# A change to a kernel

A Trainium2 kernel in raw Bass. Each change is traced through the code before it is run; then its result is given, and at the end why.

## The inputs

From the reference program:

~~~python
kernel_name = 'mk_prb_d2_jaxref_r8_49ae02'
~~~

The reference program's inputs, by name, type and shape:

~~~text
L0_attn_x: float32 [32, 256, 128]
L0_attn_W_qkv: float32 [128, 384]
L0_attn_b_qkv: float32 [384]
L0_attn_W_out: float32 [128, 128]
L0_attn_b_out: float32 [128]
L0_attn_rel_emb_k: float32 [129, 8]
L0_attn_rel_emb_v: float32 [129, 8]
L0_ffn_Wg: float32 [16, 128]
L0_ffn_We_gate: float32 [16, 64, 128]
L0_ffn_We_up: float32 [16, 64, 128]
L0_ffn_We_down: float32 [16, 128, 64]
L0_ffn_Ws_gate: float32 [256, 128]
L0_ffn_Ws_up: float32 [256, 128]
L0_ffn_Ws_down: float32 [128, 256]
L0_ffn_Wsg: float32 [1, 128]
L1_attn_q_w: float32 [128, 128]
L1_attn_k_w: float32 [128, 128]
L1_attn_v_w: float32 [128, 128]
L1_attn_o_w: float32 [128, 128]
L1_ffn_router_w: float32 [16, 128]
L1_ffn_router_b: float32 [16]
L1_ffn_w1: float32 [16, 128, 512]
L1_ffn_b1: float32 [16, 512]
L1_ffn_w2: float32 [16, 512, 128]
L1_ffn_b2: float32 [16, 128]
~~~

## The kernel

This version passes the check below. Parts that the changes do not touch are left out, as marked.

~~~python
import math
from contextlib import ExitStack
import numpy as np
import concourse.bass as bass
from concourse import mybir
from concourse.alu_op_type import AluOpType as ALU
F32 = mybir.dt.float32
BF16 = mybir.dt.bfloat16
F32R = mybir.dt.float32r
I32 = mybir.dt.int32
U32 = mybir.dt.uint32
ACT = mybir.ActivationFunctionType
AX = mybir.AxisListType
P = 128
S = 256
D = 128
H = 16
C = 8
# ... lines 19 to 29 left out
CONSTS = {"ident": P, "iota": E, "dump": 8, "distance": S, "head_scale": 4, "mask_rel": 4, "pick_head": 4 * 4 * 32}
# ... lines 31 to 36 left out
SLOPES = np.asarray([(2.0 ** (-8.0 / H)) ** (i + 1) for i in range(H)], np.float32)
def program(nc, io, nb, cap):
# ... lines 39 to 43 left out
    with ctx:
# ... lines 45 to 53 left out
        rel_v_ext = nc.dram_tensor("rel_v_ext", (NU, C), F32).ap()
# ... lines 55 to 71 left out
        ident = cview["ident"]
# ... lines 73 to 78 left out
        rel_v = sb("rel_v", [P, (S + P) * C])
        key_bias = sb("key_bias", [P, 2])
        q_bias = sb("q_bias", [P, 4])
        with ExitStack() as pa:
# ... lines 83 to 95 left out
            M_ps = bank_a("ffn_front")
# ... lines 97 to 162 left out
            def _(sp):
# ... lines 164 to 177 left out
                sp.dma_start(rel_v_ext[0:lo, :], ev[0:1, :].to_broadcast((lo, C))).then_inc(ext_sem, 16)
                sp.dma_start(rel_v_ext[lo + n:NU, :], ev[n - 1:n, :].to_broadcast((lo, C))).then_inc(ext_sem, 16)
                sp.dma_start(tri_f[:, :], io["tri"]).then_inc(tri_in, 16)
                for half in range(2):
                    sp.dma_start(rel_k[half * D // 2:(half + 1) * D // 2, :],
                                 bass.AP(tensor=ek.tensor, offset=0, ap=[[0, H // 2], [n, C], [1, n]])).then_inc(rel_k_in, 16)
# ... lines 184 to 199 left out
                for p in range(NP):
# ... lines 201 to 206 left out
                    if p == 0:
                        sp.wait_ge(ext_sem, 48)
                        sp.dma_start(rel_v[:, :], bass.AP(tensor=rel_v_ext.tensor, offset=0, ap=[[C, P], [1, (S + P) * C]])).then_inc(rel_v_in, 16)
# ... lines 210 to 221 left out
            def _(pool):
                pool.wait_ge(rows_in, 16)
                for c in range(FIRST, NK * NP):
# ... lines 225 to 232 left out
                    if new is not None:
                        pool.wait_ge(xn_done, new + 1)
                        here = residual[:, TP * new:TP * (new + 1), :]
                        pool.tensor_tensor(here, here, rview["bout"].unsqueeze(1).to_broadcast((P, TP, D)), ALU.add).then_inc(bout_added, 1)
# ... lines 237 to 247 left out
            def _(act):
                for c in range(FIRST, NK * NP):
# ... lines 250 to 256 left out
                    if new is not None:
# ... lines 258 to 261 left out
                        act.copy(xnT[new % 2][:, :], M_ps[:, :]).then_inc(xnT_moved, 1)
# ... lines 263 to 275 left out
                    if new is not None:
# ... lines 277 to 279 left out
                        act.copy(gatesT[:, :], M_ps[0:NG, :]).then_inc(gatesT_moved, 1)
            @block.vector
            def _(dve):
                links = [0]
                def link(ins):
                    links[0] += 1
                    ins.then_inc(chain, 1)
                    dve.wait_ge(chain, links[0])
# ... lines 288 to 312 left out
                def largest(p):
                    dve.wait_ge(routed, p + 1)
                    dve.tensor_copy(logit[:, :, :], M_ps[:, 0:TP * NG].rearrange("p (t e) -> p t e", e=NG)).then_inc(logits_moved, 1)
# ... lines 316 to 324 left out
                def one_hot(p):
                    if p == 0:
                        dve.wait_ge(consts_in, 16)
                    for k in range(2):
                        ins = dve.tensor_tensor(oh[:, :, k, :], cview["iota"].unsqueeze(1).to_broadcast((P, TP, E)),
                                                idx[:, :, k:k + 1].to_broadcast((P, TP, E)), ALU.is_equal)
                    link(ins)
                def gate_values(p):
# ... lines 333 to 338 left out
                    link(dve.tensor_tensor(oh[:, :, :, :], oh[:, :, :, :],
                                           gk[:, :, :].unsqueeze(3).to_broadcast((P, TP, 2, E)), ALU.mult))
# ... lines 341 to 345 left out
                def tables():
# ... lines 347 to 353 left out
                    dve.tensor_tensor(q_bias[:, :], cview["head_scale"], wview["bq"].to_broadcast((P, 4)), ALU.mult)
                    dve.tensor_tensor(rel_tab[:, 0, 0:R], far[1].to_broadcast((P, R)), far[0].to_broadcast((P, R)), ALU.subtract)
                    dve.tensor_tensor(rel_tab[:, 0, R:3 * R], rel_k[:, 0:2 * R], far[0].to_broadcast((P, 2 * R)), ALU.subtract)
                    dve.tensor_tensor(rel_tab[:, 1, 0:2 * R + 1], rel_k[:, :], far[1].to_broadcast((P, 2 * R + 1)), ALU.subtract)
                    dve.tensor_tensor(rel_tab[:, 1, 2 * R + 1:3 * R], far[0].to_broadcast((P, R - 1)),
                                      far[1].to_broadcast((P, R - 1)), ALU.subtract).then_inc(prepared, 1)
# ... lines 360 to 410 left out
            def _(pe):
                def front(c):
                    p = front_pair(c, 8)
                    if p is not None:
# ... lines 415 to 419 left out
                        for i in range(TP):
                            ins = pe.transpose(M_ps[:, i * P:(i + 1) * P], xn[:, i, :], ident)
                        ins.then_inc(turned, 1)
                    p = front_pair(c, 9)
                    if p is not None:
# ... lines 425 to 427 left out
                        for i in range(TP):
                            ins = pe.matmul(M_ps[:, i * NG:(i + 1) * NG], xnT[p % 2][:, i * P:(i + 1) * P], wview["wrouter0"],
# ... lines 430 to 432 left out
                    if p is not None:
                        pe.wait_ge(gates_done, p + 1)
                        pe.wait_ge(logits_moved, p + 1)
                        for i in range(TP):
                            ins = pe.transpose(M_ps[0:NG, i * P:(i + 1) * P], gates[:, i, :], ident)
# ... lines 438 to 469 left out
        alibi = sb("alibi", [P, H, S])
        alibi_built = sem("alibi_built")
        LATE = 4
        with ExitStack() as pm:
            def sm(name, shape, dt=F32):
                return pm.enter_context(nc.sbuf_tensor(name, shape, dt))
            def bank_m(name, n=1):
                return pm.enter_context(nc.psum_tensor(name, [P, 512 * n], F32))
            def semm(name):
                return pm.enter_context(nc.semaphore(name + "_m"))
            TP = 4
            UB = 8
            NU0 = UB * nb
            NB0 = nb + LATE
            NUL = UB * NB0
            LEAD = 4
            S_ps = bank_m("scores0", 4)
            PT_ps = bank_m("probsT0")
            O_ps = bank_m("values0")
            RV_ps = bank_m("relative_values0")
            M_ps = bank_m("projected0")
            xt = [sm(f"xt0_{i}", [P, S]) for i in range(2)]
            q_of = [sm(f"q0_heads{i}", [P, 4, S]) for i in range(2)]
            k_of = [sm(f"k0_sides{i}", [P, 2, S]) for i in range(2)]
            v_of = [sm(f"v0_heads{i}", [P, KT, 4, D]) for i in range(2)]
            rel_s = [sm(f"rel_s{i}", [P, 4, 3 * R]) for i in range(2)]
            bias = [[sm(f"rel_bias{qt}_{i}", [P, 4, S]) for i in range(3)] for qt in range(2)]
            neg = [sm(f"neg_scores0_{i}", [P, 4, S]) for i in range(2)]
            low = [sm(f"low0_{i}", [P, 4]) for i in range(3)]
            probs = [sm(f"probs0_{i}", [P, 4, S]) for i in range(3)]
            probsT = sm("probsT0_s", [P, 2, 4, KT, 4, P])
            ctx_s = sm("ctx_s", [P, S])
# ... lines 502 to 508 stand in the diff
            xn2 = [sm(f"xn2_{i}", [P, TP, D]) for i in range(2)]
            xn2T = sm("xn2T", [P, TP * P])
            stats = sm("stats1", [P, TP, 6])
            mv = sm("mv1", [P, TP, 2])
            nw = sm("nw1", [P, 4, TP])
            logit = sm("logit1", [P, TP, E])
            m8 = sm("m8_1", [P, TP, 8])
            i8 = sm("i8_1", [P, TP, 8], U32)
            idx = sm("idx1", [P, TP, 2])
            gap = sm("gap1", [P, TP])
            ex = sm("ex1", [P, TP])
            den = sm("den1", [P, TP])
            gk = sm("gk1", [P, TP, 2])
            gk2 = sm("gk2", [P, TP, 2])
            oh = sm("oh1", [P, TP, 2, E])
            chosen = sm("chosen", [P, TP, E], BF16)
            counts = sm("counts", [P, E])
            before = sm("before", [P, TP + 1, E])
            pos = sm("pos", [P, TP, E])
            posk = sm("posk", [P, TP, 2, E])
            pk = sm("pk", [P, TP, 2])
            kept = sm("kept", [P, TP, 2])
            slot = sm("slot", [P, TP, 2])
            sk = sm("sk", [P, TP, 2])
            dumpk = sm("dumpk", [P, TP, 2])
            dump_at = sm("dump_at", [P, TP, 2])
            scat_f = sm("scat_f", [P, TP, 2])
            scat = sm("scat", [P, TP, 2], U32)
            xt_in = [semm(f"xt_in{i}") for i in range(2)]
            zeros_set = semm("zeros_set")
# ... lines 539 to 544 left out
            bias_in = [[semm(f"bias_in{qt}_{i}") for i in range(3)] for qt in range(2)]
# ... lines 546 to 556 left out
            inverted = semm("inverse_sums_ready")
# ... lines 558 to 571 left out
            def bias_reads(u):
                qt, i = u % UB // 4, u % 4
                return sum(1 for v in range(u + 1) if v % UB // 4 == qt and v % 4 % 3 == i % 3)
# ... lines 575 to 663 left out
            def _(pool):
                for qt in range(2):
                    for i in range(3):
                        pool.memset(bias[qt][i][:, :, :], 0.0).then_inc(bias_zeroed, 1)
# ... lines 668 to 687 left out
                for b in range(nb + 5):
                    if b + 1 < NB0:
                        query_heads(b + 1)
                    if b == 2:
                        for h in range(H):
# ... lines 693 to 704 left out
            def _(act):
                def move(name, b):
                    if name == "q":
# ... lines 708 to 710 left out
                        act.copy(q_raw[:, :], M_ps[:, 0:S]).then_inc(spare_free, 1)
                    if name == "k":
                        act.wait_ge(spare_full, job_no[name, b])
                        if b < nb:
                            for i in range(2):
                                ins = act.activation(k_of[b % 2][:, i, :], M_ps[:, 0:S], ACT.Identity, bias=key_bias[:, i:i + 1])
                        else:
                            ins = act.copy(k_of[b % 2][:, 0, :], M_ps[:, 0:S])
                        ins.then_inc(spare_free, 1)
                    if name == "xn2T":
# ... lines 721 to 723 left out
                        act.copy(xn2T[:, :], M_ps[:, :]).then_inc(spare_free, 1)
                def exps(s, j):
                    act.wait_ge(lowest, 4 * s + j + 1)
                    w = width(s)
                    act.activation(probs[s % 3][:, j, 0:w], neg[s % 2][:, j, 0:w], ACT.Exp, bias=low[s % 3][:, j:j + 1], scale=-1.0,
                                   accum_out=sums[s // UB % 2][:, s % UB // 4, j, s % 4:s % 4 + 1]).then_inc(exped, 1)
                for s in STEPS:
                    u = s - 2
                    if 0 <= s < NUL:
                        if s >= 3:
                            act.wait_ge(turned, halves_turned(s - 2))
                        if s % UB == 0 and s >= 2 * UB:
                            act.wait_ge(inverted, s // UB - 1)
# ... lines 737 to 757 left out
            def _(dve):
                links = [0]
                def link(ins):
                    links[0] += 1
                    ins.then_inc(chain, 1)
                    dve.wait_ge(chain, links[0])
# ... lines 764 to 786 left out
                def top_two(p):
                    n = job_no["router1", p]
                    dve.wait_ge(spare_full, n)
                    dve.tensor_tensor(logit[:, :, :], M_ps[:, 0:TP * E].rearrange("p (t e) -> p t e", e=E),
                                      rview["brouter1"].unsqueeze(1).to_broadcast((P, TP, E)), ALU.add).then_inc(spare_free, 1)
# ... lines 792 to 800 left out
                    for k in range(2):
                        ins = dve.tensor_tensor(oh[:, :, k, :], cview["iota"].unsqueeze(1).to_broadcast((P, TP, E)),
                                                idx[:, :, k:k + 1].to_broadcast((P, TP, E)), ALU.is_equal)
                    link(ins)
                    dve.tensor_tensor(chosen[:, :, :], oh[:, :, 0, :], oh[:, :, 1, :], ALU.add).then_inc(chosen_done, 1)
                def top_softmax(p):
                    dve.wait_ge(ex_done, p + 1)
                    link(dve.tensor_scalar(den[:, :], ex[:, :], 1.0, None, ALU.add))
                    link(dve.reciprocal(gk[:, :, 0], den[:, :]))
                    link(dve.tensor_tensor(gk[:, :, 1], gk[:, :, 0], ex[:, :], ALU.mult))
                def slots(p):
                    n = job_no["prefix", p]
                    dve.wait_ge(spare_full, n)
                    dve.tensor_copy(before[:, :, :], M_ps[:, 0:(TP + 1) * E].rearrange("p (t e) -> p t e", e=E)).then_inc(spare_free, 1)
                    dve.wait_ge(spare_free, n)
                    link(dve.tensor_tensor(pos[:, :, :], before[:, 0:TP, :], counts[:, :].unsqueeze(1).to_broadcast((P, TP, E)), ALU.add))
                    dve.tensor_tensor(counts[:, :], counts[:, :], before[:, TP, :], ALU.add)
                    link(dve.tensor_tensor(posk[:, :, :, :], oh[:, :, :, :], pos[:, :, :].unsqueeze(2).to_broadcast((P, TP, 2, E)), ALU.mult))
# ... lines 819 to 828 left out
                def slot_weights(p):
# ... lines 830 to 832 left out
                    link(dve.reciprocal(den[:, :], den[:, :]))
                    link(dve.tensor_tensor(slot_w[:, TP * p:TP * (p + 1), :], gk2[:, :, :],
                                           den[:, :].unsqueeze(2).to_broadcast((P, TP, 2)), ALU.mult))
# ... lines 836 to 838 left out
                for s in STEPS:
                    if 0 <= s < NUL:
                        w = width(s)
                        dve.wait_ge(scored, s + LEAD)
                        if s < NU0:
                            dve.wait_ge(bias_sem(s), 32 * bias_reads(s))
                        elif s == NU0:
                            dve.wait_ge(alibi_built, H)
                        if s >= 2:
                            dve.wait_ge(exped, 4 * (s - 1))
                        for j in range(4):
                            dve.tensor_tensor_reduce(neg[s % 2][:, j, 0:w], S_ps[:, 512 * j:512 * j + w],
                                                     bias_of(s)[:, j, :] if s < NU0 else alibi[:, 4 * j + s % 4, S - w:S],
                                                     1.0, 3e38, ALU.add, ALU.min, low[s % 3][:, j:j + 1]).then_inc(lowest, 1)
                    u = s + LEAD - 1
                    if 0 <= u < NU0:
                        dve.wait_ge(scored, u + 1)
                        if u >= 2:
                            dve.wait_ge(rel_written[u % 2], 32 * (u // 2))
                        dve.tensor_copy(rel_s[u % 2][:, :, :],
                                        S_ps[:, :].rearrange("p (j w) -> p j w", j=4)[:, :, S:S + 3 * R]).then_inc(rel_moved, 1)
                    if s >= 9 and s % 4 == 1 and s // 4 - 2 < 2 * nb:
                        g = s // 4 - 2
                        dve.wait_ge(rel_valued, g + 1)
                        if g >= 2:
                            dve.wait_ge(spare_full, job_no["turn_b", g // 2 - 1])
                        dve.tensor_tensor(z[:, g % 2, :].rearrange("p (a q) -> p a q", q=4),
                                          RV_ps[:, :].rearrange("p (a q) -> p a q", q=4),
                                          cview["mask_rel"].unsqueeze(1).to_broadcast((P, P, 4)), ALU.mult).then_inc(rel_masked, 1)
                    b, r = divmod(s, UB)
                    if 1 <= b <= NB0:
                        if r == 2:
                            dve.wait_ge(valued, UB * b)
# ... lines 872 to 883 stand in the diff
                            if b < 2:
                                dve.wait_ge(zeros_set, 2)
                            else:
                                dve.wait_ge(valued, UB * (b - 1))
                            for kt in range(KT):
                                to = v_of[b % 2][:, kt, :, :]
                                heads = bass.AP(tensor=to.tensor, offset=to.offset, ap=[to.ap[0], [D + C, 4], [32, 4], [1, C]])
                                made = M_ps[:, kt * D:(kt + 1) * D].rearrange("p (j i c) -> p i j c", i=4, c=C)
                                if b < nb:
                                    ins = dve.tensor_tensor(heads, made, rview["bv"].rearrange("p (j i c) -> p i j c", i=4, c=C), ALU.add)
                                else:
                                    ins = dve.tensor_copy(heads, made)
                            ins.then_inc(spare_free, 1)
                        if name == "turn_b":
                            n = job_no[name, b]
                            dve.wait_ge(spare_full, n)
                            dve.wait_ge(ctx_moved, b + 1)
                            if b < nb:
                                link(dve.tensor_tensor(ctx_all[:, :], M_ps[:, 0:S], ctx_s[:, :], ALU.add))
                                dve.tensor_tensor(ctxT[:, :], ctx_all[:, :], M_ps[:, S:2 * S], ALU.mult).then_inc(spare_free, 1)
                            else:
                                dve.tensor_tensor(ctxT[:, :], ctx_s[:, :], M_ps[:, S:2 * S], ALU.mult).then_inc(spare_free, 1)
                        if name == "out":
                            n = job_no[name, b]
                            here = residual[:, 2 * (b % nb):2 * (b % nb) + 2, :]
                            dve.wait_ge(spare_full, n)
                            dve.tensor_tensor(here, here, M_ps[:, 0:S].rearrange("p (a d) -> p a d", a=2), ALU.add).then_inc(spare_free, 1)
                            dve.wait_ge(spare_free, n)
                        if name == "router1":
                            top_two(b)
                        if name == "prefix":
# ... lines 915 to 923 left out
                            newton()
                            newton()
                        if r == 6:
                            newton()
                            normal_end(p)
                    p = (b - 4) // 2
                    if b >= 4 and b % 2 == 0 and p < nb // 2 and r == 7:
                        top_softmax(p)
                    p = (b - 5) // 2
                    if b >= 5 and b % 2 == 1 and p < nb // 2 and r == 1:
                        slot_weights(p)
                dve.wait_ge(chain, links[0])
            @block.tensor
            def _(pe):
                def project(name, b):
                    n = job_no[name, b]
                    if n > 1 and (name != "turn_b" or b >= nb):
                        pe.wait_ge(spare_free, n - 1)
                    if name == "q":
                        pe.wait_ge(xt_in[b % 2], 16 * (b // 2 + 1))
                        ins = pe.matmul(M_ps[:, 0:S], wview["wqkv"][:, 0:D] if b < nb else wview["q1"], xt[b % 2][:, :], start=True, stop=True)
                    if name == "k":
                        ins = pe.matmul(M_ps[:, 0:S], wview["wqkv"][:, D:2 * D] if b < nb else wview["k1"], xt[b % 2][:, :], start=True, stop=True)
                    if name == "v":
                        for i in range(KT):
                            ins = pe.matmul(M_ps[:, i * D:(i + 1) * D], xt[b % 2][:, i * P:(i + 1) * P],
                                            wview["wqkv"][:, 2 * D:3 * D] if b < nb else wview["v1"],
                                            start=True, stop=True)
                    if name in ("turn_a", "turn_b"):
                        if b < nb:
                            pe.wait_ge(rel_masked, 2 * b + 2)
# ... lines 955 to 962 stand in the diff
                                for j in range(4):
                                    rows = slice(32 * j, 32 * j + 32)
                                    at = (t * 4 + i) * 32
                                    ins = pe.matmul(M_ps[rows, 0:S].rearrange("p (t g q) -> p t g q", t=2, g=8)[:, :, :, 4 * t:4 * t + 4],
                                                    cview["pick_head"][:, at:at + 32], where[:, :, :, 4 * i + j, :],
                                                    start=(i == 0), stop=(i == 3), skip_group_check=True)
                    if name == "out":
                        pe.wait_ge(spare_free, job_no["turn_b", b])
                        for i in range(2):
                            ins = pe.matmul(M_ps[:, i * D:(i + 1) * D], ctxT[:, i * P:(i + 1) * P], wview["wout"] if b < nb else wview["o1"], start=True, stop=True)
                    if name == "xn2T":
                        pe.wait_ge(xn2_done, b + 1)
                        for i in range(TP):
                            ins = pe.transpose(M_ps[:, i * P:(i + 1) * P], xn2[b % 2][:, i, :], ident)
                    if name == "router1":
                        pe.wait_ge(spare_free, job_no["xn2T", b])
                        for i in range(TP):
                            ins = pe.matmul(M_ps[:, i * E:(i + 1) * E], xn2T[:, i * P:(i + 1) * P], wview["wrouter1"], start=True, stop=True)
                    if name == "prefix":
                        pe.wait_ge(chosen_done, b + 1)
                        earlier, every = tri[:, 0:P], tri[:, P:2 * P]
                        for i in range(TP + 1):
                            o = M_ps[:, i * E:(i + 1) * E]
                            for k in range(i):
                                ins = pe.matmul(o, every, chosen[:, k, :], start=(k == 0), stop=(i == TP and k == TP - 1))
                            if i < TP:
                                ins = pe.matmul(o, earlier, chosen[:, i, :], start=(i == 0), stop=True)
                    if name != "turn_a":
                        ins.then_inc(spare_full, 1)
                def score(u):
                    b, i, qt = u // UB, u % 4, u % UB // 4
# ... lines 994 to 998 left out
                    for j in range(4):
                        rows = slice(32 * j, 32 * j + 32)
                        ins = pe.matmul(S_ps[:, 512 * j:512 * j + w], q_of[b % 2][rows, i, qt * P:(qt + 1) * P],
                                        k_of[b % 2][rows, qt if b < nb else 0, 0:w], start=True, stop=True)
                    return ins
                def relative(u):
                    b, i, qt = u // UB, u % 4, u % UB // 4
                    if u % UB == 0:
                        pe.wait_ge(q_ready, b + 1)
                    for j in range(4):
                        rows = slice(32 * j, 32 * j + 32)
                        ins = pe.matmul(S_ps[:, 512 * j + S:512 * j + S + 3 * R], q_of[b % 2][rows, i, qt * P:(qt + 1) * P],
                                        rel_tab[rows, qt, :], start=True, stop=True)
                    return ins
                def turn(u, kt):
# ... lines 1014 to 1021 left out
                    for j in range(4):
                        ins = pe.transpose(PT_ps[:, j * P:(j + 1) * P], probs[u % 3][:, j, kt * P:(kt + 1) * P], ident)
                    ins.then_inc(turned, 1)
                def value(u):
                    b, i, qt = u // UB, u % 4, u % UB // 4
# ... lines 1027 to 1035 left out
                    for kt in range(halves):
                        pt = probsT[:, qt, i, kt, :, :]
                        for j in range(4):
                            rows = slice(32 * j, 32 * j + 32)
                            ins = pe.matmul(O_ps[rows, qt * P:(qt + 1) * P], v_of[b % 2][:, kt, i, rows], pt[:, j, :],
                                            start=(u % UB == 0 and kt == 0), stop=(i == 3 and kt == halves - 1), skip_group_check=True)
                    ins.then_inc(valued, 1)
                def relative_value(g, part):
                    qt = g % 2
# ... lines 1045 to 1048 left out
                    for G in (2 * part, 2 * part + 1):
                        for kt in range(KT):
                            for t in range(4):
                                q0 = 16 * G + 4 * t
                                y0 = P * kt - P * qt - q0 + S - 4
                                ins = pe.matmul(RV_ps[32 * t:32 * t + 32, 64 * G:64 * G + 64], rel_v[:, C * y0:C * y0 + 32],
                                                probsT[:, qt, :, kt, :, q0:q0 + 4], start=(kt == 0), stop=(kt == KT - 1),
# ... lines 1056 to 1082 left out
        with ExitStack() as pc:
# ... lines 1084 to 1113 left out
            with nc.Block() as block:
# ... lines 1115 to 1142 left out
                def _(pe):
                    def turn(e, i, first, q):
# ... lines 1145 to 1149 left out
                        for j in range(QT[q][1]):
                            ins = pe.transpose(T_ps[q % 2 if zero else (q + 1) % 2][:, j * P:(j + 1) * P], xe[i][:, QT[q][0] + j, :], ident)
# ... lines 1152 to 1161 left out
                    def turn_back(e, i, q, last=False):
                        pe.wait_ge(y_moved, (e - 1) * NQ + q + 1)
                        pe.wait_ge(tr_moved, e * 6 - 3 + (q == 2) if last else e * 6 + q - 1)
                        for j in range(QT[q][1]):
                            ins = pe.transpose(T_ps[q % 2][:, j * D:(j + 1) * D], yT[(1 - i + q) % 2][:, j * P:(j + 1) * P], ident)
# ... lines 1167 to 1285 left out
                        zero = first and i == 0
                        pool.wait_ge(w_upper, e + 1)
                        pool.tensor_tensor(w1p[i][:, 1, :].bitcast(F32R), w1[i][:, :], w1p[i][:, 0, :], ALU.subtract)
                        pool.tensor_tensor(w2p[i][:, 1, :].bitcast(F32R), w2[i][:, :, :].rearrange("p f d -> p (f d)"), w2p[i][:, 0, :],
                                           ALU.subtract).then_inc(w_lower, 1)
                        if not zero:
                            store(e, i)
                    for i in range(2):
                        pool.memset(v_of[i][:, :, :, :], 0.0).then_inc(zeros_set, 1)
                    experts(pool, body)
                    store(E, 0, True)
                    for i in range(2):
                        pool.wait_ge(stored[i], 16 * (E // 2))
        with ExitStack() as pb:
            def sbb(name, shape, dt=F32):
                return pb.enter_context(nc.sbuf_tensor(name, shape, dt))
            def bank_b(name):
                return pb.enter_context(nc.psum_tensor(name, [P, 512], F32))
            def semb(name):
                return pb.enter_context(nc.semaphore(name + "_b"))
            S_ps = [bank_b(f"scores1_{j}") for j in range(4)]
            PT_ps = [bank_b(f"probsT1_{k}") for k in range(KT)]
            O_ps = bank_b("values1")
            M_ps = bank_b("projected1")
            xt = [sbb(f"xt1_{i}", [P, S]) for i in range(2)]
            q_of = [sbb(f"q1_heads{i}", [P, 4, S]) for i in range(2)]
            q_raw = sbb("q1_raw", [P, S])
            kT = [sbb(f"kT1_{i}", [P, S]) for i in range(2)]
            neg = [sbb(f"neg_scores1_{i}", [P, 4, S]) for i in range(3)]
            low = [sbb(f"low1_{i}", [P, 4]) for i in range(3)]
            probs = [sbb(f"probs1_{i}", [P, 4, S]) for i in range(3)]
# ... lines 1317 to 1323 stand in the diff
            weighted = sbb("weighted_rows", [P, 2, 2, D])
            with_one = sbb("with_one", [P, 2, D])
            with_two = [sbb(f"with_two{i}", [P, 2, D]) for i in range(2)]
            done_rows = sbb("done_rows", [P, 2, 2, D])
            done_weighted = sbb("done_weighted", [P, 2, 2, D])
            done_one = sbb("done_one", [P, 2, D])
            done_two = sbb("done_two", [P, 2, D])
            total = [sbb(f"total{i}", [P, 2, D]) for i in range(2)]
            xt_in = [semb(f"xt_in{i}") for i in range(2)]
            gathered = [semb(f"gathered{i}") for i in range(2)]
            written = [semb(f"written{i}") for i in range(2)]
            scored = semb("scores_ready")
            lowest = semb("lowest_ready")
            exped = semb("probs_ready")
            turned = semb("probsT_ready")
# ... lines 1339 to 1345 stand in the diff
            spare_full = semb("spare_full")
            spare_free = semb("spare_free")
            q_ready = semb("query_heads_ready")
            rows_weighted = semb("expert_rows_weighted")
            one_added = semb("first_expert_added")
            done_gathered = semb("done_gathered")
            done_steps = semb("done_steps")
            done_written = semb("done_written")
            both_added = semb("both_experts_added")
            UB = 8
            NB = nb - LATE
            NU1 = UB * NB
            FINISH = [6 * e + 5 for e in range(LATE)]
            def half_of(u):
                return u % UB // 4
            def width(u):
                return (half_of(u) + 1) * P
            def wide_before(u):
                return u // UB * 4 + max(0, u % UB - 4)
            job_list = [(-2, "qk", 0), (-1, "v", 0)]
            for b in range(NB + 1):
                if b + 1 < NB:
                    job_list += [(UB * b + 1, "qk", b + 1), (UB * b + 3, "v", b + 1)]
                if b >= 1:
                    job_list += [(UB * b + 5, "out", b - 1)]
            job_no = {(name, b): n + 1 for n, (_, name, b) in enumerate(job_list)}
            jobs_at = {}
            for s, name, b in job_list:
                jobs_at.setdefault(s, []).append((name, b))
            STEPS = range(-2, UB * NB + 9)
            block = pb.enter_context(nc.Block())
# ... lines 1377 to 1398 left out
            def _(pool):
# ... lines 1400 to 1410 left out
                def finish(e):
# ... lines 1412 to 1417 left out
                    pool.tensor_tensor(done_weighted[:, :, :, :], done_rows[:, :, :, :],
                                       slot_w[:, 2 * e:2 * e + 2, :].unsqueeze(3).to_broadcast((P, 2, 2, D)), ALU.mult).then_inc(done_steps, 1)
# ... lines 1420 to 1428 left out
                for b in range(NB):
# ... lines 1430 to 1436 left out
                    pool.tensor_tensor(weighted[:, :, :, :], expert_rows[b % 2][:, :, :, :],
                                       slot_w[:, 2 * (LATE + b):2 * (LATE + b) + 2, :].unsqueeze(3).to_broadcast((P, 2, 2, D)),
# ... lines 1439 to 1452 left out
            def _(act):
                def move(name, b):
                    n = job_no[name, b]
                    if name == "qk":
# ... lines 1457 to 1459 left out
                        act.copy(q_raw[:, :], M_ps[:, 0:S])
                        act.copy(kT[b % 2][:, :], M_ps[:, S:2 * S]).then_inc(spare_free, 1)
                    elif name == "v":
# ... lines 1463 to 1467 left out
                        for a in range(KT):
                            to = v_of[b % 2][:, a, :, :]
                            ins = act.copy(bass.AP(tensor=to.tensor, offset=to.offset, ap=[to.ap[0], [D + C, 4], [32, 4], [1, C]]),
                                           M_ps[:, a * D:(a + 1) * D].rearrange("p (j i c) -> p i j c", i=4, c=C))
                        ins.then_inc(spare_free, 1)
                for s in STEPS:
                    if 0 <= s < NU1:
# ... lines 1475 to 1478 left out
                        if i == 0 and g >= 2:
                            act.wait_ge(inverted, g - 1)
                        for j in range(2):
                            act.wait_ge(lowest, 4 * s + j + 1)
                            act.activation(probs[s % 3][:, j, 0:w], neg[s % 3][:, j, 0:w], ACT.Exp,
                                           bias=low[s % 3][:, j:j + 1], scale=-1.0,
                                           accum_out=sums[g % 2][:, j, i:i + 1]).then_inc(exped, 1)
# ... lines 1486 to 1491 left out
                    if 0 <= s < NU1:
                        for j in range(2, 4):
                            act.wait_ge(lowest, 4 * s + j + 1)
                            act.activation(probs[s % 3][:, j, 0:w], neg[s % 3][:, j, 0:w], ACT.Exp,
                                           bias=low[s % 3][:, j:j + 1], scale=-1.0,
                                           accum_out=sums[g % 2][:, j, i:i + 1]).then_inc(exped, 1)
                    for name, b in jobs_at.get(s - 1, ()):
                        move(name, b)
            @block.vector
            def _(dve):
                for s in STEPS:
                    if s >= 7 and s % 4 == 3 and s // 4 - 1 < 2 * NB:
                        g = s // 4 - 1
                        dve.wait_ge(valued, 4 * (g + 1))
                        dve.tensor_copy(rinvT[:, :], O_ps[:, P:2 * P]).then_inc(inverse_moved, 1)
                        dve.wait_ge(inverse_moved, g + 1)
                        if g >= 4:
                            dve.wait_ge(spare_full, job_no["out", g // 2 - 2])
                        dve.tensor_tensor(ctxT[g // 2 % 2][:, g % 2 * P:(g % 2 + 1) * P], O_ps[:, 0:P], rinvT[:, :],
                                          ALU.mult).then_inc(normed, 1)
                    if 0 <= s < NU1:
                        w, i = width(s), s % 4
                        dve.wait_ge(scored, s + 1)
                        if s == 0:
                            dve.wait_ge(alibi_built, H)
                        if s >= 3:
                            dve.wait_ge(exped, 4 * (s - 2))
                        for j in range(4):
                            dve.tensor_tensor_reduce(neg[s % 3][:, j, 0:w], S_ps[j][:, 0:w],
                                                     alibi[:, 4 * j + i, S - w:S], 1.0, 3e38, ALU.add, ALU.min,
                                                     low[s % 3][:, j:j + 1]).then_inc(lowest, 1)
                    u = s - 2
                    if 0 <= u < NU1:
                        dve.wait_ge(turned, u + 1 + wide_before(u))
                        if u >= 3:
                            dve.wait_ge(valued, u - 2)
                        dve.tensor_copy(probsT[u % 3][:, 0, :, :].rearrange("p g q -> p (g q)"), PT_ps[0][:, :]).then_inc(moved0, 1)
# ... lines 1529 to 1539 stand in the diff
                            dve.wait_ge(both_added, b + 1)
                            if b >= 2:
                                dve.wait_ge(written[b % 2], 16 * (b // 2))
                            dve.tensor_tensor(total[b % 2][:, :, :], M_ps[:, 0:S].rearrange("p (a d) -> p a d", a=2),
                                              with_two[b % 2][:, :, :], ALU.add).then_inc(spare_free, 1)
            @block.tensor
            def _(pe):
                def project(name, b):
                    n = job_no[name, b]
                    if n > 1:
                        pe.wait_ge(spare_free, n - 1)
                    if name == "qk":
                        pe.wait_ge(xt_in[b % 2], 16 * (b // 2 + 1))
                        pe.matmul(M_ps[:, 0:S], wview["q1"], xt[b % 2][:, :], start=True, stop=True)
                        ins = pe.matmul(M_ps[:, S:2 * S], wview["k1"], xt[b % 2][:, :], start=True, stop=True)
                    elif name == "v":
                        for i in range(KT):
                            ins = pe.matmul(M_ps[:, i * D:(i + 1) * D], xt[b % 2][:, i * P:(i + 1) * P], wview["v1"],
                                            start=True, stop=True)
                    elif name == "out":
                        pe.wait_ge(normed, 2 * b + 2)
                        for i in range(2):
                            ins = pe.matmul(M_ps[:, i * D:(i + 1) * D], ctxT[b % 2][:, i * P:(i + 1) * P], wview["o1"],
                                            start=True, stop=True)
                    ins.then_inc(spare_full, 1)
                def score(u):
                    b, w, i, q0 = u // UB, width(u), u % 4, half_of(u) * P
                    if u % UB == 0:
                        pe.wait_ge(spare_free, job_no["qk", b])
                        pe.wait_ge(q_ready, b + 1)
                    if u >= 1:
                        pe.wait_ge(lowest, 4 * u)
                    for j in range(4):
                        rows = slice(32 * j, 32 * j + 32)
                        ins = pe.matmul(S_ps[j][:, 0:w], q_of[b % 2][rows, i, q0:q0 + P],
                                        kT[b % 2][rows, 0:w], start=True, stop=True)
                    ins.then_inc(scored, 1)
                def turn(u):
                    pe.wait_ge(exped, 4 * (u + 1))
                    for kt in range(half_of(u) + 1):
                        if kt == 0 and u >= 1:
                            pe.wait_ge(moved0, u)
                        if kt == 1 and wide_before(u):
                            pe.wait_ge(moved1, wide_before(u))
                        for j in range(4):
                            ins = pe.transpose(PT_ps[kt][:, j * P:(j + 1) * P], probs[u % 3][:, j, kt * P:(kt + 1) * P], ident)
                        ins.then_inc(turned, 1)
                def value(u):
                    b, g, i = u // UB, u // 4, u % 4
                    pe.wait_ge(moved0, u + 1)
                    if half_of(u):
                        pe.wait_ge(moved1, wide_before(u + 1))
                    if i == 0 and g >= 1:
                        pe.wait_ge(normed, g)
                    if u % UB == 0:
                        pe.wait_ge(spare_free, job_no["v", b])
                    n = half_of(u) + 1
                    for kt in range(n):
                        for j in range(4):
                            rows = slice(32 * j, 32 * j + 32)
                            ins = pe.matmul(O_ps[rows, 0:P], v_of[b % 2][:, kt, i, rows], probsT[u % 3][:, kt, j, :],
# ... lines 1601 to 1607 stand in the diff
                        turn(s - 2)
                    if 0 <= s - 3 < NU1:
                        value(s - 3)
                    if 0 <= s + 1 < NU1:
                        score(s + 1)
                    for name, b in jobs_at.get(s, ()):
                        project(name, b)
def shape_constants(nb, cap):
    T = nb * S
    p = np.arange(P)
    back = p[:, None] + P - np.arange(S)[None, :]
    turn = np.zeros((P, 4, 4, 32))
    for t in range(4):
        for i in range(4):
            for ch in range(C):
                turn[32 * t + np.arange(4) * C + ch, t, i, C * i + ch] = 1
    c = {
        "ident": np.eye(P),
        "iota": np.broadcast_to(np.arange(E), (P, E)),
        "dump": (E * cap + p[:, None, None] + P * np.arange(4)[None, :, None] + T * np.arange(2)[None, None, :]).reshape(P, 8),
        "distance": np.where(back >= 0, back, 1e30),
        "head_scale": -(C ** -0.5) * (p[:, None] // C % 4 == np.arange(4)),
        "mask_rel": 3 - p[:, None] % 32 // C == np.arange(4),
        "pick_head": turn.reshape(P, -1),
    }
    consts = np.concatenate([np.asarray(c[n], np.float32) for n in CONSTS], axis=1)
    tri = np.concatenate([p[:, None] < p[None, :], np.ones((P, P))], axis=1)
    named = {"consts": consts, "tri": tri}
    return {n: v.astype(np.float32) for n, v in named.items()}
def capacity(tokens):
    return max(1, int(math.ceil(1.25 * tokens * 2 / E)))
# ... lines 1639 to 1677 left out
~~~

## The check

Each version is built for the chip and then run in the instruction-level simulator with its race detector on. The run must end, and the outputs must be finite and agree with the reference within bounds. A version can fail by a data race, a semaphore race, a deadlock, NaN or inf, wrong values, a read of memory that it has not written, or a refusal by the build. The simulator fills memory that was never written with NaN and refuses most reads of bytes that still belong to an earlier tile. The race detector takes semaphore waits and drains, with what follows from them, as order. Queue order serves between TensorE's matmuls and transposes, except in the row-tile case below; on another engine it does not order a compute instruction's write after an earlier compute instruction's read, whatever the distance. It also counts as data races, when nothing orders them, two engines on one PSUM bank and 32-partition quadrant, reads included; two matmuls from different row tiles of one tiling mode into one bank and quadrant; and two Pool instructions in which different Q7 cores both read or both write the same 16 partitions, the cores being counted from each operand's start partition. A wait on an engine's compute instruction covers its earlier compute instructions. Most reads of SBUF or PSUM bytes last written under another tensor's name are refused, padding included.

## Change 1, to the kernel above

~~~diff
--- before.py
+++ after.py
@@ -502,7 +502,6 @@
             sums = [sm(f"sums0_{i}", [P, 2, 4, 4]) for i in range(2)]
             q_raw = sm("q0_raw", [P, S])
             rinv = sm("rinv0", [P, 2, H])
-            rinv_c = sm("rinv0_c", [P, 2, H, C])
             ctx_all = sm("ctx_all", [P, S])
             ctxT = sm("ctxT0", [P, S])
             z = sm("z0", [P, 2, 512])
@@ -872,12 +871,9 @@
                             dve.tensor_copy(ctx_s[:, :], O_ps[:, 0:S]).then_inc(ctx_moved, 1)
                         if r == 3:
                             dve.wait_ge(exped, 4 * UB * b)
-                            link(dve.reciprocal(rinv[:, :, :], sums[(b - 1) % 2][:, :, :, :].rearrange("p t j i -> p t (j i)")))
                             if b >= 2:
                                 dve.wait_ge(spare_full, job_no["turn_b", b - 2])
-                            dve.tensor_copy(rinv_c[:, :, :, :].rearrange("p t h c -> p (t h) c"),
-                                            rinv[:, :, :].rearrange("p t h -> p (t h)").unsqueeze(2).to_broadcast((P, 2 * H, C))
-                                            ).then_inc(inverted, 1)
+                            dve.reciprocal(rinv[:, :, :], sums[(b - 1) % 2][:, :, :, :].rearrange("p t j i -> p t (j i)")).then_inc(inverted, 1)
                     for name, b in jobs_at.get(s - 1, ()):
                         if name == "v":
                             dve.wait_ge(spare_full, job_no[name, b])
@@ -955,8 +951,7 @@
                         if name == "turn_a" or b >= nb:
                             pe.wait_ge(inverted, b + 1)
                             for qt in range(2):
-                                ins = pe.matmul(M_ps[:, S + qt * P:S + (qt + 1) * P], rinv_c[:, qt, :, :].rearrange("p h c -> p (h c)"), ident,
-                                                start=True, stop=True)
+                                ins = pe.transpose(M_ps[:, S + qt * P:S + (qt + 1) * P], rinv[:, qt, :].unsqueeze(2).to_broadcast((P, H, C)), ident)
                         where = z[:, :, :].rearrange("p t (g h q) -> p t g h q", g=8, q=4)
                         for t in () if b >= nb else range(0, 2) if name == "turn_a" else range(2, 4):
                             for i in range(4):
@@ -1317,7 +1312,6 @@
             probsT = [sbb(f"probsT1_s{i}", [P, KT, 4, P]) for i in range(3)]
             sums = [sbb(f"sums1_{i}", [P, 4, 4]) for i in range(2)]
             rinv = sbb("rinv1", [P, H])
-            rinv_c = sbb("rinv1_c", [P, H, C])
             rinvT = sbb("rinv1_T", [P, P])
             ctxT = [sbb(f"ctxT1_{i}", [P, S]) for i in range(2)]
             expert_rows = [sbb(f"expert_rows_{i}", [P, 2, 2, D]) for i in range(2)]
@@ -1339,7 +1333,6 @@
             moved0 = semb("probsT_first_half_moved")
             moved1 = semb("probsT_second_half_moved")
             valued = semb("values_ready")
-            one_inverse = semb("inverse_sums_of_heads")
             inverted = semb("inverse_sums_ready")
             inverse_moved = semb("turned_inverse_moved")
             normed = semb("context_ready")
@@ -1529,11 +1522,9 @@
                         if u % 4 == 3:
                             g = u // 4
                             dve.wait_ge(exped, 16 * (g + 1))
-                            dve.reciprocal(rinv[:, :], sums[g % 2][:, :, :].rearrange("p j i -> p (j i)")).then_inc(one_inverse, 1)
-                            dve.wait_ge(one_inverse, g + 1)
                             if g >= 1:
                                 dve.wait_ge(valued, 4 * g)
-                            dve.tensor_copy(rinv_c[:, :, :], rinv[:, :].unsqueeze(2).to_broadcast((P, H, C))).then_inc(inverted, 1)
+                            dve.reciprocal(rinv[:, :], sums[g % 2][:, :, :].rearrange("p j i -> p (j i)")).then_inc(inverted, 1)
                     for name, b in jobs_at.get(s - 1, ()):
                         if name == "out":
                             dve.wait_ge(spare_full, job_no[name, b])
@@ -1601,7 +1592,7 @@
                                             start=(i == 0 and kt == 0), stop=(i == 3 and kt == n - 1), skip_group_check=True)
                     if i == 3:
                         pe.wait_ge(inverted, g + 1)
-                        ins = pe.matmul(O_ps[:, P:2 * P], rinv_c[:, :, :].rearrange("p h c -> p (h c)"), ident, start=True, stop=True)
+                        ins = pe.transpose(O_ps[:, P:2 * P], rinv[:, :].unsqueeze(2).to_broadcast((P, H, C)), ident)
                     ins.then_inc(valued, 1)
                 for s in STEPS:
                     if 0 <= s - 2 < NU1:
~~~

### Trace

1. The diff, hunk by hunk.
 a. `rinv_c = sm("rinv0_c", [P, 2, H, C])` goes: 1024 bytes per partition in the first attention phase.
 b. DVE at `r == 3`: the linked reciprocal and the broadcasting `tensor_copy` become one reciprocal that increments `inverted`. The `turn_b` wait now precedes it.
 c. PE in `turn_a` (or `turn_b` for `b >= nb`): two matmuls of `rinv_c` against `ident` become two transposes of a [P, H, C] view of `rinv[:, qt, :]` into `M_ps[:, S + qt * P:...]`.
 d. The second phase's `rinv_c`, 512 bytes, goes.
 e. `one_inverse` goes.
 f. Second-phase DVE: one reciprocal increments `inverted`, after the wait on `valued`.
 g. PE in `value`, `i == 3`: a transpose of the [P, H, C] view of `rinv` into `O_ps[:, P:2 * P]`.

2. Allocation. Both phases shrink, and no printed line still names `rinv_c` or `one_inverse`. Later tensors move down by 1024 or 512 bytes, which keeps 4-byte alignment. Space can only improve.

3. First-phase values. Before, `rinv_c[p, t, h, c] = rinv[p, t, h]`, and the matmul gave row `8h + c` of `M_ps` the value `rinv[p, t, h]` at column `p`. The new view has steps 1 over H=16 and 0 over C=8, again 128 elements in order `8h + c`. The transpose is `in.T @ identity`, so row `8h + c`, column `p` receives the same number. For `h = 3, c = 5` that is row 29 in both versions. `rinv[:, qt, :]` holds the `(j i)` heads, as before. The values agree.

4. Operand legality. Dimension 0 still steps one row over 128 partitions; the later dims are element steps along the partition, `[1, 16]` and `[0, 8]`. A repeated source read names no output twice. The output is [128, 128] fp32 in PSUM, 512 bytes inside the 2 KiB bank: columns 256..383 and 384..511 in the first phase, 128..255 in the second. Input, identity and output are all fp32, and a transpose writes the input dtype. Fast weight load needs a non-fp32 dtype, so its chunk rule is not involved.

5. Does the builder accept a three-dimensional transpose input? Printed transposes use views with one free dimension, such as `gates[:, i, :]`. Matmul moving operands with several dims appear (`where[:, :, :, 4 * i + j, :]`), but no printed stationary one does. The Trainium skill describes an operand as a start address and up to four step and count pairs, which fits this view. Whether the builder compares shapes literally is not visible. This stays a residual risk, not a finding.

6. `has_written` bits. In the first phase the transposes come before the `pick_head` matmuls, whose `start=(i == 0)` clears the bits and whose i = 1..3 then add. In that loop nothing from the transpose falls inside a group. In `turn_b` for `b < nb` no transpose is issued; for `b >= nb` no `pick_head` matmul is issued. In the second phase the transpose follows `stop=(i == 3 and kt == n - 1)`, so the values' group is finished; the next one starts with `i == 0 and kt == 0`. The transposed columns are written once, and the default of `transpose` is the one all other transposes into reused banks rely on for overwriting, for instance `PT_ps`. If fp32 transposes accumulated, probsT would already be wrong on its second use.

7. First phase, write to `rinv` against PE reads. At b = 1 DVE waits `exped >= 32`, then writes; no earlier reader exists. PE waits `inverted >= 1` for batch 0. At b = 2, DVE waits `spare_full` at `job_no["turn_b", 0]`. `turn_a` has no increment, but it is issued before `turn_b` on PE and matmuls complete in order, so the count covers its reads of `rinv`. At b = NB0 the wait names `turn_b` NB0-2, where a late batch reads inside `turn_b` itself. The wait stands before the reciprocal, so it orders the write.

8. `sums` reuse. ACT at `s = 16` waits `inverted >= 1`, the reciprocal that read `sums[0]`. Formerly `inverted` sat on the following copy; now it sits on the reader itself. One increment per block remains, so PE's `b + 1` and ACT's `s // UB - 1` keep their meaning.

9. Does the new order deadlock? Of `inverted`, `turn_b` of b-2 needs no more than `inverted >= b-1`, already given in the previous block, and the same wait stood before the copy that carried `inverted`. Moving it across one reciprocal adds no cycle.

10. What did the removed `link` also order? It covered all earlier DVE work at `r == 3`. `ctx_s`: read in `turn_b` of batch b, which PE issues only after `inverted >= b + 1`, so after that link in block b+1; the next write comes at `r == 2` of block b+2, before its link. The link never covered that pair. PE's later jobs wait `spare_free`, and `ctx_s` follows `valued`. `neg` and `low` are closed by `exped`. `oh` and `pos` carry links of their own in the printed lines, and the link on `posk` covers the update of `counts` just before it. `links[0]` counts at build time, so the later thresholds, including the final `dve.wait_ge(chain, links[0])`, shrink with it. Lines 764 to 786 and 819 to 832 are partly left out.

11. Second phase, `rinv`. For g = 0 DVE waits `exped >= 16`; PE waits `inverted >= 1`. For g = 1 DVE waits `valued >= 4`, and the fourth increment is attached to the very transpose that read `rinv`. For the last g the same holds with `4 * g`. The single wait closes both reuse and overwrite.

12. Removed wait on `one_inverse`. `rinvT`: read by the ctxT multiply of g-1, overwritten at g. DVE waits `valued >= 4 * (g + 1)`; PE passed `normed >= g` before `value(4g)`, so the read is over. `neg[s % 3]` waits `exped >= 4 * (s - 2)`, `probsT[u % 3]` waits `valued >= u - 2`. `ctxT` waits the `out` job. Nothing leaned on `one_inverse` but the copy that is gone.

13. Bank sharing. `O_ps` is read by DVE after `valued >= 4 * (g + 1)`, and PE returns to it after `normed >= g`. The transpose's increment is the last one of the group, so it precedes DVE's read. `M_ps` keeps its `spare_full` and `spare_free` waits. The row tile is the full 128 as before.

14. Weighing. No race, stall or change of value follows from the printed lines. The riskiest new access is the transpose's reading of the step-0 view of `rinv`; its order is closed by `pe.wait_ge(inverted, g + 1)` and `dve.wait_ge(valued, 4 * g)`. The remaining doubt is a builder refusal of the three-dimensional input. The forecast is a pass.

Verdict before the run: it passes the check (chance of passing: 75 in 100).

### Result

The version was refused by the build.

~~~text
AssertionError: matmul: the stationary operand (lhsT) lowers to [[32, 128], [1, 16], [0, 8]], which must be a [K, M] pattern with exactly one free dimension (got 3 dims including the partition dim); slice or rearrange lhsT so its free dims merge (the compiler back end: "RHS AP can only have one free dimension")
  line 1666, in kernel: program(nc, io, nb, cap)
  line 932, in program: @block.tensor
  line 1075, in _: project(name, b)
  line 954, in project: ins = pe.transpose(M_ps[:, S + qt * P:S + (qt + 1) * P], rinv[:, qt, :].unsqueeze(2).to_broadcast((P, H, C)), ident)
~~~

## Trying a fix

The build refuses the first-phase `pe.transpose` in `project`: its input is the stationary operand, which may have only one free dimension. In `[[32, 128], [1, 16], [0, 8]]`, 32 is the row of `rinv` (2 * H), 128 the partitions, 16 the heads at step 1, and 8 the repeats at step 0 from `unsqueeze(2).to_broadcast((P, H, C))`. Steps 1 and 0 cannot merge. Step 5 left this as a doubt only. The same view stands in the second phase's `value`. The repair must supply 128 adjacent elements in order 8h + c. Swapping operands would leave heads along columns. Letting each reciprocal read `sums` through the step-0 view and write `rinv` with C copies supplies them, while the removed copies, `link` and `one_inverse` stay removed.

~~~diff
--- before.py
+++ after.py
@@ -502,5 +502,5 @@
             sums = [sm(f"sums0_{i}", [P, 2, 4, 4]) for i in range(2)]
             q_raw = sm("q0_raw", [P, S])
-            rinv = sm("rinv0", [P, 2, H])
+            rinv = sm("rinv0", [P, 2, H, C])
             ctx_all = sm("ctx_all", [P, S])
             ctxT = sm("ctxT0", [P, S])
@@ -874,5 +874,7 @@
                             if b >= 2:
                                 dve.wait_ge(spare_full, job_no["turn_b", b - 2])
-                            dve.reciprocal(rinv[:, :, :], sums[(b - 1) % 2][:, :, :, :].rearrange("p t j i -> p t (j i)")).then_inc(inverted, 1)
+                            dve.reciprocal(rinv[:, :, :, :].rearrange("p t h c -> p (t h) c"),
+                                           sums[(b - 1) % 2][:, :, :, :].rearrange("p t j i -> p (t j i)").unsqueeze(2).to_broadcast((P, 2 * H, C))
+                                           ).then_inc(inverted, 1)
                     for name, b in jobs_at.get(s - 1, ()):
                         if name == "v":
@@ -952,5 +954,5 @@
                             pe.wait_ge(inverted, b + 1)
                             for qt in range(2):
-                                ins = pe.transpose(M_ps[:, S + qt * P:S + (qt + 1) * P], rinv[:, qt, :].unsqueeze(2).to_broadcast((P, H, C)), ident)
+                                ins = pe.transpose(M_ps[:, S + qt * P:S + (qt + 1) * P], rinv[:, qt, :, :].rearrange("p h c -> p (h c)"), ident)
                         where = z[:, :, :].rearrange("p t (g h q) -> p t g h q", g=8, q=4)
                         for t in () if b >= nb else range(0, 2) if name == "turn_a" else range(2, 4):
@@ -1312,5 +1314,5 @@
             probsT = [sbb(f"probsT1_s{i}", [P, KT, 4, P]) for i in range(3)]
             sums = [sbb(f"sums1_{i}", [P, 4, 4]) for i in range(2)]
-            rinv = sbb("rinv1", [P, H])
+            rinv = sbb("rinv1", [P, H, C])
             rinvT = sbb("rinv1_T", [P, P])
             ctxT = [sbb(f"ctxT1_{i}", [P, S]) for i in range(2)]
@@ -1525,5 +1527,7 @@
                             if g >= 1:
                                 dve.wait_ge(valued, 4 * g)
-                            dve.reciprocal(rinv[:, :], sums[g % 2][:, :, :].rearrange("p j i -> p (j i)")).then_inc(inverted, 1)
+                            dve.reciprocal(rinv[:, :, :],
+                                           sums[g % 2][:, :, :].rearrange("p j i -> p (j i)").unsqueeze(2).to_broadcast((P, H, C))
+                                           ).then_inc(inverted, 1)
                     for name, b in jobs_at.get(s - 1, ()):
                         if name == "out":
@@ -1593,5 +1597,5 @@
                     if i == 3:
                         pe.wait_ge(inverted, g + 1)
-                        ins = pe.transpose(O_ps[:, P:2 * P], rinv[:, :].unsqueeze(2).to_broadcast((P, H, C)), ident)
+                        ins = pe.transpose(O_ps[:, P:2 * P], rinv[:, :, :].rearrange("p h c -> p (h c)"), ident)
                     ins.then_inc(valued, 1)
                 for s in STEPS:
~~~

Both transposes now read 128 contiguous elements, so the free dimensions merge. The values and semaphore counts stay as traced, and the waits before each reciprocal still protect `rinv` from overwriting. Against the passing kernel, the phases still save 128 and 64 bytes per partition. New risks are a reciprocal that refuses a step-0 input, a left-out use of `rinv`, or an ordering fault hidden behind the refusal; each looks small. Chance of passing: 87 in 100.

The patched version passed the check.

The run confirms that the build takes both flattened inputs and the reciprocals with a repeated source, and that order and values hold in the simulator; the patched version was not run on a chip. The patch cures the fault for the check. It gives up most of the space saved: `rinv` grows eightfold, to 1024 and 512 bytes per partition. The two phases' hunks were not tested apart. The try asked for adjacent elements, which is more than the message asks: one free dimension with another uniform step would meet that rule too.

## Why change 1 failed

The rule that decides comes from the message: lhsT must be a [K, M] pattern with exactly one free dimension. Two free dims such as these, of counts 16 and 8, merge only if the outer step equals the inner step times the inner count; a repeat of step 0 gives a product of 0, against an outer step of 1. Before the change, `rinv_c` held the repeat in memory, and `rearrange("p h c -> p (h c)")` met the rule with an outer step of 8 = 1 * 8.

On a chip. The build refuses this version, so no program exists and nothing reaches a chip.

The trace in hindsight. Step 5 went wrong. It asked the right question about the three-dimensional input, then set it aside as "a residual risk, not a finding". It leaned on the general operand encoding of up to four step and count pairs, which describes what an operand can hold and not what the builder accepts as lhsT.

The printed code held the clue that step 5 itself half recorded. Moving operands may keep several dims, as in `where[:, :, :, 4 * i + j, :]`, while every printed stationary operand of the kernel before the change has one free dim. That kernel even wrote the repeat out in `rinv_c` and flattened it before using it as lhsT. Trying the same merge on the new view would have shown that it fails.

Step 4, headed operand legality, checked the partition step, banks and dtype but never the number of free dims for the stationary role. The refused build tested none of the value, ordering and reuse steps. The patched version ran with `pe.transpose` and the change's waits in place, and passed.

To carry over. When a change feeds a broadcast or rearranged view to a matmul's lhsT or to a transpose's input, lower it to step and count pairs and check that the free dims merge into one. An inner step of 0 under an outer step of 1 does not merge, so such a view is refused as it stands. Writing the repeat out in memory is one remedy, and the instruction that produces the values may write it directly.
